# A change to a kernel

A Trainium2 kernel in raw Bass. Each change is traced through the code before it is run; then its result is given, and at the end why.

## The inputs

The reference program's inputs, by name, type and shape:

~~~text
x: float32 [128, 128, 256]
adj: int32 [128, 128, 128]
L0_gnn_W_fc: float32 [32, 256]
L0_gnn_W_attn: float32 [1, 64]
L1_gnn_attn_w: float32 [3, 512]
L1_gnn_attn_b: float32 [3]
L1_gnn_W1: float32 [3, 256, 1024]
L1_gnn_b1: float32 [3, 1024]
L1_gnn_W2: float32 [3, 1024, 256]
L1_gnn_b2: float32 [3, 256]
L1_gnn_g1: float32 [3, 256]
L1_gnn_beta1: float32 [3, 256]
L1_gnn_g2: float32 [3, 256]
L1_gnn_beta2: float32 [3, 256]
~~~

## The kernel

This version passes the check below. Parts that the changes do not touch are left out, as marked.

~~~python
from contextlib import ExitStack
import concourse.bass as bass
from concourse import mybir
ALU = mybir.AluOpType
ACT = mybir.ActivationFunctionType
AX = mybir.AxisListType.X
F32 = mybir.dt.float32
F32R = mybir.dt.float32r
BF16 = mybir.dt.bfloat16
I32 = mybir.dt.int32
P = 128
T = 4
EPS = 1e-5
SLOPE = 0.2
BIG = 2.0 ** 100
class Step:
    def __init__(self, s, off=0, off0=0):
        self.s, self.off, self.off0 = s, off, off0
    def nth(self, unit, per=1, j=None):
        return unit * per + (per if j is None else j) + self.off * per
    def nth0(self, group, per=1, j=None):
        return group * per + (per if j is None else j) + self.off0 * per
def build(nc, x, adj, w_fc, w_attn0, attn_w, attn_b, w1, b1, w2, b2, g1, beta1, g2, beta2, out):
    B, N, D = x.shape
    L = w1.shape[0]
    F = w1.shape[2]
    O = w_fc.shape[0]
    K1 = D // P
    C = F // P
    G = B // T
    CH = 8
    PER = L * CH
    FILL = 7
    U = L * G
    assert N == P and K1 == 2 and C == 8 and L == 3 and G % CH == 0
    def layer(n):
        return n % PER // CH
    def group(n):
        return n // PER * CH + n % CH
# ... lines 40 to 42 left out
    xs_u = nc.dram_tensor("x_scratch", (L * G, P, T, D), F32, kind="Internal").ap()
    r_u = nc.dram_tensor("r_scratch", (G, P, T, D), F32, kind="Internal").ap()
    m_u = nc.dram_tensor("m_scratch", (G, P, T, P // 2), I32, kind="Internal").ap()
    ctx = ExitStack()
    with ctx:
        def sb(name, shape, dt=F32):
            return ctx.enter_context(nc.sbuf_tensor(name, shape, dt))
        def sem(name):
            return ctx.enter_context(nc.semaphore(name))
# ... lines 52 to 70 left out
        neg_half = sb("neg_half", [P, T])
# ... lines 72 to 92 left out
        rinv = sb("rinv", [P, T])
        st1 = sb("st1", [P, T, 6])
        mv1 = sb("mv1", [P, T, 2])
        ve1 = sb("ve1", [P, T])
        rs1 = sb("rs1", [P, T])
        nm1 = sb("nm1", [P, T])
        st2 = sb("st2", [P, T, 6])
        mv2 = sb("mv2", [P, T, 2])
        ve2 = sb("ve2", [P, T])
        rs2 = sb("rs2", [P, T])
        nm2 = sb("nm2", [P, T])
        xin = [sb(f"xin{i}", [P, T, D]) for i in range(2)]
        h0 = [sb(f"h0_{i}", [P, T, D]) for i in range(2)]
# ... lines 106 to 113 left out
        rinv0 = sb("rinv0", [P, T])
        st3 = sb("st3", [P, T, 6])
        mv3 = sb("mv3", [P, T, 2])
        ve3 = sb("ve3", [P, T])
        rs3 = sb("rs3", [P, T])
        nm3 = sb("nm3", [P, T])
        st4 = sb("st4", [P, T, 6])
        mv4 = sb("mv4", [P, T, 2])
        ve4 = sb("ve4", [P, T])
        rs4 = sb("rs4", [P, T])
        nm4 = sb("nm4", [P, T])
        HC = C // 2
        raw1 = [xb, [ub, vb]]
        raw2 = [hb, [xo, elu_r]]
        bank = [ctx.enter_context(nc.psum_tensor(f"bank{i}", [P, 512], F32)) for i in range(4)]
        ps_y = bank[2:4]
        turn = [0, 1, 2, 3, 0, 2, 1, 3]
        ps_s = ctx.enter_context(nc.psum_tensor("ps_s", [P, T * P], F32))
        ps_s0 = ctx.enter_context(nc.psum_tensor("ps_s0", [P, T * P], F32))
        ps_u = [ctx.enter_context(nc.psum_tensor(f"ps_u{i}", [P, 512], F32)) for i in range(2)]
# ... lines 134 to 139 left out
        v_ps = sem("v_ps")
        pro = sem("pro")
        w_hi_ready = sem("w_hi_ready")
        w_ready = sem("w_ready")
        b1_ready = sem("b1_ready")
        adj_in = sem("adj_in")
# ... lines 146 to 167 left out
        st1_ready = sem("st1_ready")
        mv1_ready = sem("mv1_ready")
        ve1_ready = sem("ve1_ready")
        rs1_ready = sem("rs1_ready")
        nm1_ready = sem("nm1_ready")
        z_ready = sem("z_ready")
        h_scaled = sem("h_scaled")
# ... lines 175 to 182 left out
        ff2_done = sem("ff2_done")
        v_done = sem("v_done")
        st2_ready = sem("st2_ready")
        mv2_ready = sem("mv2_ready")
        ve2_ready = sem("ve2_ready")
        rs2_ready = sem("rs2_ready")
        nm2_ready = sem("nm2_ready")
        z2_ready = sem("z2_ready")
        xo_scaled = sem("xo_scaled")
# ... lines 192 to 207 left out
        st3_ready = sem("st3_ready")
        mv3_ready = sem("mv3_ready")
        ve3_ready = sem("ve3_ready")
        rs3_ready = sem("rs3_ready")
        nm3_ready = sem("nm3_ready")
        x_made = sem("x_made")
        st4_ready = sem("st4_ready")
        mv4_ready = sem("mv4_ready")
        ve4_ready = sem("ve4_ready")
        rs4_ready = sem("rs4_ready")
        nm4_ready = sem("nm4_ready")
        h0_ready = sem("h0_ready")
        def live(u):
            return 0 <= u < U
        def early_step(v):
            return v - FILL if v < CH else 2 + L * (v - CH)
# ... lines 224 to 227 left out
        def early(s):
            return stage_of.get(s, {}).get(0)
        def middle(s):
            return stage_of.get(s, {}).get(1)
        def late(s):
            return stage_of.get(s, {}).get(2)
        def end(s):
            return stage_of.get(s, {}).get(3)
        XO_IDLE = 5
        def ahead(v):
            return v > CH
        def only_middle(s):
            return middle(s) is not None and early(s) is None and late(s) is None
        def residual_x(v):
            return xin[1] if v < CH else xin[0]
        def made(v):
            return xo if v < XO_IDLE else xin[1] if v < CH else h0[v % 2]
        def low_done(eng, st, s, c):
            eng.wait_ge(g_lo_ready, st.nth(s, C, c + 1))
        def pick(units, st, u):
            if isinstance(st.off, int):
                return units[u]
            return units[bass.ds(st.off0 + u, 1)].rearrange("o n t d -> (o n) t d")
        def steps(eng, body, rest, s_rest):
            for s in range(-FILL, PER):
                if s == s_rest:
                    rest()
                body(Step(s))
            n = G // CH - 2
            with eng.Fori(0, n) as i:
                i = nc.s_assert_within(i, 0, n - 1, skip_runtime_bounds_check_because="the loop ends before n")
                for s in range(PER, 2 * PER):
                    body(Step(s, i * PER, i * CH))
            for s in range(U - PER, U + 2):
                body(Step(s))
        def all_graphs(row):
            return row.unsqueeze(1).to_broadcast((P, T, D))
        def affine(eng, st, u):
            l = layer(u)
            last = l == L - 1
            eng.wait_ge(z2_ready, st.nth(u))
            eng.tensor_tensor(xo[:, :, :], xo[:, :, :], all_graphs(g2_row[:, l, :]), ALU.mult).then_inc(xo_scaled, 1)
            eng.wait_ge(xo_scaled, st.nth(u))
            eng.tensor_tensor(xo[:, :, :], xo[:, :, :], all_graphs(beta2_row[:, l, :]),
                              ALU.add).then_inc(xo_shifted if last else xo_ready, 1)
        def residual(eng, st, u):
            if layer(u) == L - 1:
                eng.wait_ge(xo_shifted, st.nth0(group(u)))
                eng.wait_ge(r_in, 16 * st.nth0(group(u)))
                eng.tensor_tensor(xo[:, :, :], xo[:, :, :], xin[1][:, :, :], ALU.add).then_inc(xo_ready, 1)
        block = ctx.enter_context(nc.Block())
        @block.sync
        def _(sp):
            def spread(v):
                return v.partition_broadcast(P)
# ... lines 283 to 291 left out
            def raw_weights(l):
                if l >= 2:
                    sp.wait_ge(w_hi_ready, 2 * K1 * (l - 1))
                    sp.wait_ge(w_ready, 2 * K1 * (l - 1))
                    sp.wait_ge(b1_ps, l - 1)
                for k in range(K1):
                    sp.dma_start(raw1[l % 2][k].rearrange("p t d -> p (t d)"),
                                 w1[l, k * P:(k + 1) * P, :]).then_inc(w_in[l], 16)
                    sp.dma_start(raw2[l % 2][k][:, :, :], w2[l].rearrange("(c p) d -> p c d", p=P)[
                        :, k * HC:(k + 1) * HC, :]).then_inc(w_in[l], 16)
            def rest():
                raw_weights(2)
                sp.wait_ge(w_ready, 2 * K1 * 2)
                sp.wait_ge(w_hi_ready, 2 * K1 * 2)
                sp.dma_start(xo[:, 0:L, :], spread(b2)).then_inc(rows_in, 16)
                sp.dma_start(bb_row[:, :, :], spread(beta1)).then_inc(rows_in, 16)
                sp.dma_start(aw_row[:, :, :], spread(attn_w)).then_inc(rows_in, 16)
                sp.dma_start(ab_col[:, :], spread(attn_b)).then_inc(rows_in, 16)
                sp.dma_start(g1_row[:, :, :], spread(g1)).then_inc(rows_in, 16)
                sp.dma_start(g2_row[:, :, :], spread(g2)).then_inc(rows_in, 16)
                sp.dma_start(beta2_row[:, :, :], spread(beta2)).then_inc(rows_in, 16)
            raw_weights(0)
            raw_weights(1)
            def body(st):
                s = st.s
                v0, v1, v2, v3 = early(s), middle(s), late(s), end(s)
                if v3 is not None and v3 < CH:
                    sp.wait_ge(x1_ready, st.nth0(v3))
                    sp.dma_start(pick(r_u, st, v3), elu_r[:, :, :]).then_inc(r_out, 16)
                if v0 is not None and not ahead(v0):
                    if v0:
                        sp.wait_ge(h0_ready, st.nth0(v0 - 1))
                    sp.dma_start(xin[0][:, :, :], pick(x_u, st, v0)).then_inc(xin_in, 16)
                if v2 is not None and v2 <= XO_IDLE:
                    if v2:
                        sp.wait_ge(x1_ready, st.nth0(v2 - 1))
# ... lines 328 to 332 left out
                if live(s + 3):
                    if live(s + 2):
                        sp.wait_ge(scores_ready, st.nth(s + 2))
                    sp.dma_start(m1[(s + 3) % 2][:, :, :].bitcast(I32), pick(m_u, st, group(s + 3))).then_inc(m_in, 16)
                    if layer(s + 3) == 0 and (group(s + 3) < CH or group(s + 3) == G - 1):
                        sp.wait_ge(h_out, 16 * st.nth0(group(s + 3)))
                    if live(s + 1):
# ... lines 340 to 342 left out
                if live(s - 2):
                    if s >= PER and live(s + 4) and layer(s + 4) == 0 and group(s + 4) % CH == CH - 1:
                        sp.wait_ge(h_out, 16 * st.nth0(group(s + 4)))
                    sp.wait_ge(xo_ready, st.nth(s - 2))
                    l, g = layer(s - 2), group(s - 2)
                    dst = pick(out_u, st, g) if l == L - 1 else pick(xs_u, st, (l + 1) * G + g)
                    sp.dma_start(dst, xo[:, :, :]).then_inc(y_out, 16)
                if live(s - 1) and layer(s - 1) == L - 1:
                    sp.dma_start(xin[1][:, :, :], pick(r_u, st, group(s - 1))).then_inc(r_in, 16)
                if v0 is not None:
# ... lines 353 to 355 left out
                    sp.dma_start(adj_i[:, :, :], pick(adj_u, st, v0)).then_inc(adj_in, 16)
                if v3 is not None:
                    sp.wait_ge(r_out, 16 * st.nth0(v3))
                    sp.wait_ge(m_out, 16 * st.nth0(v3))
                    sp.wait_ge(x_made, st.nth0(v3))
                    sp.dma_start(pick(xs_u, st, v3), made(v3)[:, :, :]).then_inc(h_out, 16)
                if v2 is not None and XO_IDLE < v2 < CH:
                    sp.wait_ge(h_out, 16 * st.nth0(v2 - 1))
                    sp.dma_start(xin[1][:, :, :], pick(x_u, st, v2)).then_inc(xr_in, 16)
                if v1 is not None:
                    sp.wait_ge(masks_ready, st.nth0(v1))
                    sp.dma_start(pick(m_u, st, v1), m_new[:, :, :].bitcast(I32)).then_inc(m_out, 16)
                if v2 is not None and v2 >= CH:
                    sp.wait_ge(x1_ready, st.nth0(v2))
                    sp.dma_start(pick(r_u, st, v2), elu_r[:, :, :]).then_inc(r_out, 16)
                v = early(s + 1)
                if v is not None and ahead(v):
                    sp.dma_start(xin[0][:, :, :], pick(x_u, st, v)).then_inc(xin_in, 16)
            steps(sp, body, rest, -FILL + 1)
# ... lines 375 to 379 left out
        def _(pe):
# ... lines 381 to 385 left out
            def bias_shift(l):
                pe.wait_ge(w_in[l], 16 * 2 * K1)
                if l == 2:
                    pe.wait_ge(b1_ready, 1)
                for c in range(C):
                    for k in range(K1):
                        mm = pe.matmul(bank[0][:, l * C + c:l * C + c + 1],
                                       raw1[l % 2][k].rearrange("p t d -> p (t d)")[:, c * P:(c + 1) * P],
                                       beta1_col[:, l, k:k + 1], start=(k == 0), stop=(k == K1 - 1))
                mm.then_inc(b1_ps, 1)
# ... lines 396 to 398 left out
            def score_rows(scores, mask, dot, done):
                for t in range(T):
                    pe.matmul(scores[:, t * P:(t + 1) * P], dot[:, 1, t:t + 1].to_broadcast((P, P)), ident[:, :],
                              is_transpose=True, start=(t == 0), stop=True, skip_group_check=True)
                pe.matmul(scores[:, :], ident_b[:, :], mask.rearrange("p t m -> p (t m)"),
                          start=False, stop=True, skip_group_check=True).then_inc(done, 1)
            def turn_weights(dst, done):
                for t in range(T):
                    mm = pe.transpose(dst[:, t * P:(t + 1) * P], e1[:, t, :], ident[:, :])
                mm.then_inc(done, 1)
            def aggregate(weights, rows, done):
                for t in range(T):
                    pe.matmul(ps_u[t // 2][:, t % 2 * D:(t % 2 + 1) * D], weights[:, t, :], rows[:, t, :],
                              start=True, stop=True).then_inc(done, 1)
            def body(st):
# ... lines 414 to 416 left out
                def hidden(c):
# ... lines 418 to 423 left out
                    if c == 0:
                        pe.wait_ge(zt_hi_ready, st.nth(s, K1))
                        pe.wait_ge(zt_lo_ready, st.nth(s))
                    if bank[turn[c]] in ps_y and c < 4 and live(s - 1):
                        pe.wait_ge(v_done, st.nth(s - 1, 2, turn[c] - 1))
                    if c >= 4:
                        low_done(pe, st, s, turn[:4].index(turn[c]))
# ... lines 431 to 437 left out
                def second(r):
# ... lines 439 to 442 left out
                    for c in range(C):
# ... lines 444 to 446 left out
                        for n, (g, w) in enumerate(((g_hi, w2_hi), (g_hi, w2_lo), (g_lo, w2_hi))):
                            mm = pe.matmul(y, g[:, c, r * P:(r + 1) * P], w[:, l, c, :],
                                           start=(c == 0 and n == 0), stop=(c == C - 1 and n == 2))
                    mm.then_inc(ff2_done, 1)
                hidden(0)
# ... lines 452 to 470 left out
                if v1 is not None:
                    pe.wait_ge(dots0_ready, st.nth0(v1, 2 * T))
                    pe.wait_ge(masks0_ready, st.nth0(v1))
                    if v1:
                        pe.wait_ge(et0_ready, st.nth0(v1 - 1))
                    score_rows(ps_s0, m0[:, :, :], dots0, scores0_ready)
                for c in range(4, C):
                    hidden(c)
                if live(s + 1):
                    pe.wait_ge(z_ready, st.nth(s + 1))
                    for k in range(K1):
                        for t in range(T):
                            mm = pe.transpose(ps_u[k][:, t * P:(t + 1) * P], ub[:, t, k * P:(k + 1) * P], ident[:, :])
                    mm.then_inc(zt_ps, 1)
                second(0)
                second(1)
                if v2 is not None:
                    pe.wait_ge(et0_ready, st.nth0(v2))
                    if live(s + 1):
                        pe.wait_ge(zt_lo_ready, st.nth(s + 1))
                    elif late(s - 1) is not None:
                        pe.wait_ge(elu_parts, st.nth0(late(s - 1)))
                    aggregate(et0, h0[v2 % 2], agg0_done)
                second(2)
                if live(s + 2):
                    pe.wait_ge(e_ready, st.nth(s + 2))
                    turn_weights(ps_s, et_ps)
                second(3)
            steps(pe, body, lambda: bias_shift(2), -FILL + 2)
        @block.scalar
        def _(act):
            def high_halves(l):
                act.wait_ge(w_in[l], 16 * 2 * K1)
                for k in range(K1):
                    act.activation(w1_hi[:, l, k, :], raw1[l % 2][k].rearrange("p t d -> p (t d)"), ACT.Copy,
                                   scale=g1_col[:, l, k:k + 1]).then_inc(w_hi_ready, 1)
                    act.activation(w2_hi[:, l, k * HC:(k + 1) * HC, :], raw2[l % 2][k][:, :, :],
                                   ACT.Copy).then_inc(w_hi_ready, 1)
            act.wait_ge(const_in, 16 * 5)
            high_halves(0)
            high_halves(1)
            act.wait_ge(w_ready, 2 * K1 * 2)
            act.wait_ge(b1_ready, 1)
            def exps(scores, cols):
                for t in range(T):
                    src = scores[:, t * P:(t + 1) * P]
                    act.activation(e1[:, t, :], src, ACT.Exp, bias=cols[:, 0, t:t + 1])
                    a = act.activation(src, src, ACT.Exp, bias=cols[:, 1, t:t + 1], scale=SLOPE)
                return a
            def normed(dst, src, rs, nm, function):
                for t in range(T):
                    a = act.activation(dst[:, t, :], src[:, t, :], function, bias=nm[:, t:t + 1], scale=rs[:, t:t + 1])
                return a
            def body(st):
                s = st.s
                v0, v1, v2, v3 = early(s), middle(s), late(s), end(s)
                def turned0():
                    if v2 is not None:
                        act.wait_ge(et0_ps, st.nth0(v2))
                        if v2:
                            act.wait_ge(agg0_done, st.nth0(v2 - 1, T))
                        act.activation(et0.rearrange("p t m -> p (t m)"), ps_s0[:, :], ACT.Copy).then_inc(et0_ready, 1)
                def first_norm():
                    if live(s + 1):
                        act.wait_ge(nm1_ready, st.nth(s + 1))
                        normed(ub, ub, rs1, nm1, ACT.Identity).then_inc(z_ready, 1)
                if live(s):
                    for c in range(C):
                        act.wait_ge(ff1_done, st.nth(s, C, c + 1))
                        block_in = bank[turn[c]][:, :]
                        bias = b1_eff[:, layer(s), c:c + 1]
                        act.activation(g_hi[:, c, :], block_in, ACT.Gelu, bias=bias).then_inc(g_hi_ready, 1)
                        act.wait_ge(g_hi_ready, st.nth(s, C, c + 1))
                        act.activation(block_in, block_in, ACT.Gelu, bias=bias).then_inc(gelu_done, 1)
                        if c == 1:
                            turned0()
                        if c == 4:
                            first_norm()
                else:
                    turned0()
                    first_norm()
                if live(s + 1):
                    act.wait_ge(zt_ps, st.nth(s + 1))
                    for k in range(K1):
                        act.activation(zt_hi[:, k, :], ps_u[k][:, :], ACT.Copy).then_inc(zt_hi_ready, 1)
                if live(s + 2):
                    act.wait_ge(cc_ready, st.nth(s + 2))
                    exps(ps_s, cc).then_inc(e12_ready, 1)
                if live(s - 1):
                    act.wait_ge(nm2_ready, st.nth(s - 1))
                    if live(s - 2):
                        act.wait_ge(y_out, 16 * st.nth(s - 2))
                    else:
                        act.wait_ge(h_out, 16 * XO_IDLE)
                    normed(xo, vb, rs2, nm2, ACT.Identity).then_inc(z2_ready, 1)
                if v3 is not None:
                    act.wait_ge(nm3_ready, st.nth0(v3))
                    normed(made(v3), elu_r, rs3, nm3, ACT.Relu).then_inc(x_made, 1)
                if v2 is not None:
                    act.wait_ge(rinv0_ready, st.nth0(v2))
                    if v2:
                        act.wait_ge(r_out, 16 * st.nth0(v2 - 1))
                        act.wait_ge(x_made, st.nth0(v2 - 1))
                    if live(s - 1):
                        act.wait_ge(z2_ready, st.nth(s - 1))
                    for t in range(T):
                        if t % 2 == 0:
                            act.wait_ge(agg0_done, st.nth0(v2, T, t + 2))
                        src = ps_u[t // 2][:, t % 2 * D:(t % 2 + 1) * D]
                        act.activation(elu_e[:, t, :], src, ACT.Exp, scale=rinv0[:, t:t + 1])
                        a = act.activation(elu_r[:, t, :], src, ACT.Relu, scale=rinv0[:, t:t + 1])
                    a.then_inc(elu_parts, 1)
                if live(s + 2):
                    act.wait_ge(et_ps, st.nth(s + 2))
                    if live(s + 1):
                        act.wait_ge(agg_done, st.nth(s + 1, T))
                    act.activation(et.rearrange("p t m -> p (t m)"), ps_s[:, :], ACT.Copy).then_inc(et_ready, 1)
                if v0 is not None:
                    act.wait_ge(nm4_ready, st.nth0(v0))
                    if v0 >= 2:
                        act.wait_ge(agg0_done, st.nth0(v0 - 2, T))
                    if v0 >= CH + 2:
                        act.wait_ge(h_out, 16 * st.nth0(v0 - 2))
                    normed(h0[v0 % 2], xin[0], rs4, nm4, ACT.Relu).then_inc(h0_ready, 1)
                if v1 is not None:
                    act.wait_ge(cc0_ready, st.nth0(v1))
                    if live(s + 2):
                        act.wait_ge(et_ps, st.nth(s + 2))
                    exps(ps_s0, cc0).then_inc(e12_0_ready, 1)
            steps(act, body, lambda: high_halves(2), -FILL + 2)
        @block.vector
        def _(dve):
            done = [0]
            def link(ins):
                done[0] += 1
                ins.then_inc(pro, 1)
                dve.wait_ge(pro, done[0])
            link(dve.memset(neg_half[:, :], -0.5))
            dve.wait_ge(const_in, 16 * 5)
            dve.wait_ge(v_ps, 1)
            link(dve.tensor_copy(v_row.rearrange("p a d -> p (a d)"), ps_s[:, :]))
            def low_halves(l):
                dve.wait_ge(w_in[l], 16 * 2 * K1)
                for k in range(K1):
                    dve.wait_ge(w_hi_ready, 2 * (K1 * l + k) + 1)
                    dve.scalar_tensor_tensor(out=w1_lo[:, l, k, :], in0=raw1[l % 2][k].rearrange("p t d -> p (t d)"),
                                             scalar=g1_col[:, l, k:k + 1], in1=w1_hi[:, l, k, :].bitcast(F32),
                                             op0=ALU.mult, op1=ALU.subtract).then_inc(w_ready, 1)
                    dve.wait_ge(w_hi_ready, 2 * (K1 * l + k) + 2)
                    dve.tensor_tensor(w2_lo[:, l, k * HC:(k + 1) * HC, :], raw2[l % 2][k][:, :, :],
                                      w2_hi[:, l, k * HC:(k + 1) * HC, :].bitcast(F32),
                                      ALU.subtract).then_inc(w_ready, 1)
            def biases(l0, l1):
                dve.wait_ge(b1_ps, l1)
                dve.tensor_tensor(b1_eff[:, l0:l1, :].rearrange("p l c -> p (l c)"), bank[0][:, l0 * C:l1 * C],
                                  b1_col[:, l0:l1, :].rearrange("p l c -> p (l c)"), ALU.add).then_inc(b1_ready, 1)
            def rest():
                low_halves(2)
                biases(2, L)
                dve.wait_ge(rows_in, 16 * 7)
                link(dve.tensor_tensor(bb_row[:, :, :], bb_row[:, :, :], xo[:, 0:L, :], ALU.add))
            dve.wait_ge(ident_ready, 3)
            low_halves(0)
            low_halves(1)
            biases(0, 2)
            def branch_biases(nth, u, scores, sm, dot, cols, per_head, steps_sem, ready):
                dve.tensor_reduce(sm[:, 0, :], scores.rearrange("p (t m) -> p t m", t=T), AX, ALU.max)
                if per_head is None:
                    dve.tensor_copy(sm[:, 1, :], dot[:, 0, :]).then_inc(steps_sem, 1)
                else:
                    dve.tensor_scalar(sm[:, 1, :], dot[:, 0, :], per_head, None, ALU.add).then_inc(steps_sem, 1)
                dve.wait_ge(steps_sem, nth(u, 3, 1))
                dve.tensor_tensor(sm[:, 2, :], sm[:, 0, :], sm[:, 1, :], ALU.add).then_inc(steps_sem, 1)
                dve.wait_ge(steps_sem, nth(u, 3, 2))
                dve.scalar_tensor_tensor(out=sm[:, 3, :], in0=sm[:, 2, :], scalar=SLOPE, in1=sm[:, 2, :],
                                         op0=ALU.mult, op1=ALU.max).then_inc(steps_sem, 1)
                dve.wait_ge(steps_sem, nth(u, 3, 3))
                dve.tensor_tensor(cols[:, 0, :], sm[:, 1, :], sm[:, 3, :], ALU.subtract)
                dve.scalar_tensor_tensor(out=cols[:, 1, :], in0=sm[:, 1, :], scalar=SLOPE, in1=sm[:, 3, :],
                                         op0=ALU.mult, op1=ALU.subtract).then_inc(ready, 1)
            def weights(nth, u, scores, rs, ri, e12, e_done, r_done):
                dve.wait_ge(e12, nth(u))
                for t in range(T):
                    ins = dve.scalar_tensor_tensor(out=e1[:, t, :], in0=e1[:, t, :], scalar=1.0,
                                                   in1=scores[:, t * P:(t + 1) * P], op0=ALU.mult, op1=ALU.max,
                                                   accum_out=rs[:, t:t + 1])
                ins.then_inc(e_done, 1)
                dve.wait_ge(e_done, nth(u))
                dve.reciprocal(ri[:, :], rs[:, :]).then_inc(r_done, 1)
            def row_dots(nth, u, dot, rows, vec, ready, graphs=range(T)):
                for t in graphs:
                    for j in range(2):
                        if t:
                            dve.wait_ge(ready, nth(u, 2 * T, 2 * t + j - 1))
                        dve.tensor_tensor_reduce(junk[:, j, :], rows[:, t, :], vec(j), 1.0, 0.0,
                                                 ALU.mult, ALU.add, dot[:, j, t:t + 1]).then_inc(ready, 1)
            def statistics(rows, st_t, ready):
                for t in range(T):
                    ins = dve.bn_stats(st_t[:, t, :], rows[:, t, :])
                ins.then_inc(ready, 1)
            def variance(nth, u, st_t, mv, ve, mv_ready, ve_ready):
                for t in range(T):
                    ins = dve.bn_aggr(mv[:, t, :], st_t[:, t, :])
                ins.then_inc(mv_ready, 1)
                dve.wait_ge(mv_ready, nth(u))
                dve.tensor_scalar(ve[:, :], mv[:, :, 1], EPS, None, ALU.add).then_inc(ve_ready, 1)
            def shift(nth, u, mv, rs, nm, rs_ready, nm_ready):
                dve.wait_ge(rs_ready, nth(u))
                dve.scalar_tensor_tensor(out=nm[:, :], in0=mv[:, :, 0], scalar=-1.0, in1=rs[:, :],
                                         op0=ALU.mult, op1=ALU.mult).then_inc(nm_ready, 1)
            def body(st):
                s = st.s
                v0, v1, v2, v3 = early(s), middle(s), late(s), end(s)
                def g_low(c):
                    if live(s):
                        dve.wait_ge(gelu_done, st.nth(s, C, c + 1))
                        dve.tensor_tensor(g_lo[:, c, :], bank[turn[c]][:, :], g_hi[:, c, :].bitcast(F32),
                                          ALU.subtract).then_inc(g_lo_ready, 1)
                def first_biases():
                    if v1 is not None:
                        dve.wait_ge(scores0_ready, st.nth0(v1))
                        branch_biases(st.nth0, v1, ps_s0, small0, dots0, cc0, None, max0_steps, cc0_ready)
                def second_statistics():
                    if live(s - 1):
                        dve.wait_ge(v_done, st.nth(s - 1, 2))
                        statistics(vb, st2, st2_ready)
                        dve.wait_ge(st2_ready, st.nth(s - 1))
                def second_variance():
                    if live(s - 1):
                        variance(st.nth, s - 1, st2, mv2, ve2, mv2_ready, ve2_ready)
                def second_shift():
                    if live(s - 1):
                        shift(st.nth, s - 1, mv2, rs2, nm2, rs2_ready, nm2_ready)
                if live(s - 1):
                    dve.wait_ge(h_ready, st.nth(s - 1))
                    if live(s - 2):
                        dve.wait_ge(z2_ready, st.nth(s - 2))
                    if late(s - 1) is not None:
                        dve.wait_ge(x1_ready, st.nth0(late(s - 1)))
                    for r in range(2):
                        dve.wait_ge(ff2_done, st.nth(s - 1, T, 2 * r + 2))
                        dve.tensor_tensor(vb[:, 2 * r:2 * r + 2, :], ps_y[r].rearrange("p (t d) -> p t d", d=D),
                                          hb[(s - 1) % 2][:, 2 * r:2 * r + 2, :], ALU.add).then_inc(v_done, 1)
                second_statistics()
                g_low(0)
                second_variance()
                if live(s + 1):
                    dve.wait_ge(rinv_ready, st.nth(s + 1))
                    if live(s):
                        dve.wait_ge(h_ready, st.nth(s))
                        dve.wait_ge(zt_ps, st.nth(s))
                    if live(s + 2):
                        dve.wait_ge(dots_ready, st.nth(s + 2, 2 * T))
                    if early(s - 1) is not None:
                        dve.wait_ge(dots0_ready, st.nth0(early(s - 1), 2 * T))
                    for t in range(T):
                        if t % 2 == 0:
                            dve.wait_ge(agg_done, st.nth(s + 1, T, t + 2))
                        ins = dve.scalar_tensor_tensor(
                            out=ub[:, t, :], in0=ps_u[t // 2][:, t % 2 * D:(t % 2 + 1) * D],
                            scalar=rinv[:, t:t + 1], in1=xb[(s + 1) % 2][:, t, :], op0=ALU.mult, op1=ALU.add)
                    ins.then_inc(u_done, 1)
                    dve.wait_ge(u_done, st.nth(s + 1))
                    statistics(ub, st1, st1_ready)
                    dve.wait_ge(st1_ready, st.nth(s + 1))
                g_low(1)
                if live(s + 1):
                    variance(st.nth, s + 1, st1, mv1, ve1, mv1_ready, ve1_ready)
                    shift(st.nth, s + 1, mv1, rs1, nm1, rs1_ready, nm1_ready)
                if live(s + 2):
                    dve.wait_ge(scores_ready, st.nth(s + 2))
                    if live(s + 1):
                        dve.wait_ge(e12_ready, st.nth(s + 1))
                    l2 = layer(s + 2)
                    branch_biases(st.nth, s + 2, ps_s, small, dots[s % 2], cc, ab_col[:, l2:l2 + 1], max_steps, cc_ready)
                g_low(2)
                g_low(3)
                second_shift()
                g_low(4)
                if v3 is not None:
                    shift(st.nth0, v3, mv3, rs3, nm3, rs3_ready, nm3_ready)
                g_low(5)
                if v0 is not None:
                    dve.wait_ge(xin_in, 16 * st.nth0(v0))
                    statistics(xin[0], st4, st4_ready)
                    dve.wait_ge(st4_ready, st.nth0(v0))
                g_low(6)
                if v0 is not None:
                    variance(st.nth0, v0, st4, mv4, ve4, mv4_ready, ve4_ready)
                g_low(7)
                if live(s + 1):
                    for k in range(K1):
                        dve.wait_ge(zt_hi_ready, st.nth(s + 1, K1, k + 1))
                        ins = dve.tensor_tensor(zt_lo[:, k, :], ps_u[k][:, :], zt_hi[:, k, :].bitcast(F32),
                                                ALU.subtract)
                    ins.then_inc(zt_lo_ready, 1)
                if only_middle(s):
                    first_biases()
                if live(s + 2):
                    weights(st.nth, s + 2, ps_s, rsum, rinv, e12_ready, e_ready, rinv_ready)
                if not only_middle(s):
                    first_biases()
                if live(s + 3):
                    dve.wait_ge(x_in, 16 * st.nth(s + 3))
                    if live(s + 1):
                        dve.wait_ge(h_scaled, st.nth(s + 1))
                        dve.wait_ge(zt_ps, st.nth(s + 1))
                    l3 = layer(s + 3)
                    row_dots(st.nth, s + 3, dots[(s + 3) % 2], xb[(s + 3) % 2],
                             lambda j: aw_row[:, l3, j * D:(j + 1) * D], dots_ready, range(T // 2))
                if v0 is not None:
                    shift(st.nth0, v0, mv4, rs4, nm4, rs4_ready, nm4_ready)
                if live(s + 3):
                    row_dots(st.nth, s + 3, dots[(s + 3) % 2], xb[(s + 3) % 2],
                             lambda j: aw_row[:, l3, j * D:(j + 1) * D], dots_ready, range(T // 2, T))
                if v2 is not None:
                    dve.wait_ge(elu_parts, st.nth0(v2))
                    dve.scalar_tensor_tensor(out=elu_e.rearrange("p t d -> p (t d)"),
                                             in0=elu_e.rearrange("p t d -> p (t d)"), scalar=1.0,
                                             in1=elu_r.rearrange("p t d -> p (t d)"),
                                             op0=ALU.min, op1=ALU.add).then_inc(elu_sum, 1)
                    dve.wait_ge(elu_sum, st.nth0(v2))
                    if v2 < CH:
                        dve.wait_ge(xr_in, 16 * st.nth0(v2))
                    dve.scalar_tensor_tensor(out=elu_r.rearrange("p t d -> p (t d)"),
                                             in0=elu_e.rearrange("p t d -> p (t d)"), scalar=-1.0,
                                             in1=residual_x(v2).rearrange("p t d -> p (t d)"),
                                             op0=ALU.add, op1=ALU.add).then_inc(x1_ready, 1)
                    dve.wait_ge(x1_ready, st.nth0(v2))
                    statistics(elu_r, st3, st3_ready)
                    dve.wait_ge(st3_ready, st.nth0(v2))
                    dve.tensor_copy(spare[:, 2:2 + T], neg_half[:, :])
                    variance(st.nth0, v2, st3, mv3, ve3, mv3_ready, ve3_ready)
                if v1 is not None:
                    weights(st.nth0, v1, ps_s0, rsum0, rinv0, e12_0_ready, e0_ready, rinv0_ready)
                if v0 is not None:
                    dve.wait_ge(h0_ready, st.nth0(v0))
                    if live(s + 3):
                        dve.wait_ge(dots_ready, st.nth(s + 3, 2 * T))
                    row_dots(st.nth0, v0, dots0, h0[v0 % 2], lambda j: v_row[:, j, :], dots0_ready)
                    dve.wait_ge(adj_in, 16 * st.nth0(v0))
                    if v0:
                        dve.wait_ge(m_out, 16 * st.nth0(v0 - 1))
                    dve.tensor_tensor(m_new[:, :, :], adj_i[:, :, :], eye_i[:, :].unsqueeze(1).to_broadcast((P, T, P)),
                                      ALU.add).then_inc(masks_sum, 1)
                if s - 2 == U - 1:
                    affine(dve, st, s - 2)
                    residual(dve, st, s - 2)
            steps(dve, body, rest, -FILL + 2)
        @block.gpsimd
        def _(pool):
            pool.memset(ident[:, :], 0.0).then_inc(zeroed, 1)
            pool.memset(ident_b[:, :], 0.0).then_inc(zeroed, 1)
            pool.wait_ge(zeroed, 2)
            for m in (ident, ident_b):
                pool.affine_select(out=m[:, :], in_=m[:, :], compare_op=ALU.not_equal, fill=1.0, base=0,
                                   pattern=[[-1, P]], channel_multiplier=1).then_inc(ident_ready, 1)
            pool.wait_ge(ident_ready, 2)
            pool.tensor_copy(eye_i[:, :], ident[:, :]).then_inc(ident_ready, 1)
            pool.wait_ge(ident_ready, 3)
            def take_waits(j):
                pool.tensor_tensor(spare[:, j:j + 1], neg_half[:, 0:1], neg_half[:, 0:1], ALU.mult)
            def inverse_root(nth, u, ve, rs, ve_ready, rs_ready):
                pool.wait_ge(ve_ready, nth(u))
                pool.tensor_tensor(rs[:, :], ve[:, :], neg_half[:, :], ALU.pow).then_inc(rs_ready, 1)
            def body(st):
                s = st.s
                v0, v1, v2 = early(s), middle(s), late(s)
                if live(s - 2) and s - 2 < U - 1:
                    affine(pool, st, s - 2)
                if live(s - 1):
                    inverse_root(st.nth, s - 1, ve2, rs2, ve2_ready, rs2_ready)
                if live(s + 1):
                    inverse_root(st.nth, s + 1, ve1, rs1, ve1_ready, rs1_ready)
                if live(s - 2) and s - 2 < U - 1:
                    residual(pool, st, s - 2)
                if live(s + 1):
                    l = layer(s + 1)
                    pool.wait_ge(z_ready, st.nth(s + 1))
                    if live(s - 1):
                        pool.wait_ge(v_done, st.nth(s - 1, 2))
                    h = hb[(s + 1) % 2]
                    pool.tensor_tensor(h[:, :, :], ub[:, :, :], all_graphs(g1_row[:, l, :]), ALU.mult).then_inc(h_scaled, 1)
                if live(s + 1):
                    pool.wait_ge(h_scaled, st.nth(s + 1))
                    pool.tensor_tensor(h[:, :, :], h[:, :, :], all_graphs(bb_row[:, l, :]), ALU.add).then_inc(h_ready, 1)
                if v0 is not None:
                    inverse_root(st.nth0, v0, ve4, rs4, ve4_ready, rs4_ready)
                if v1 is not None:
                    pool.wait_ge(masks_sum, st.nth0(v1))
                    take_waits(1)
                    pool.tensor_scalar(m_new[:, :, :], m_new[:, :, :], 0.0, -BIG,
                                       ALU.is_le, ALU.mult).then_inc(masks_ready, 1)
                if v0 is not None:
                    pool.wait_ge(adj_in, 16 * st.nth0(v0))
                    if v0:
                        pool.wait_ge(scores0_ready, st.nth0(v0 - 1))
                    take_waits(0)
                    pool.tensor_scalar(m0[:, :, :], adj_i[:, :, :], 0.0, -BIG,
                                       ALU.is_equal, ALU.mult).then_inc(masks0_ready, 1)
                if v2 is not None:
                    inverse_root(st.nth0, v2, ve3, rs3, ve3_ready, rs3_ready)
            steps(pool, body, lambda: None, -FILL + 1)
_INS = ["x", "adj", "L0_gnn_W_fc", "L0_gnn_W_attn", "L1_gnn_attn_w", "L1_gnn_attn_b", "L1_gnn_W1", "L1_gnn_b1",
        "L1_gnn_W2", "L1_gnn_b2", "L1_gnn_g1", "L1_gnn_beta1", "L1_gnn_g2", "L1_gnn_beta2"]
def kernel(**inputs):
    import numpy as np
    import concourse.bacc as bacc
    from concourse import mybir as mb
    from concourse.bass_utils import run_bass_kernel_spmd
    nc = bacc.Bacc("TRN2", target_bir_lowering=False, num_devices=1, dynamic_dma_scratch_size=1024)
    arrays, args = {}, []
    for name in _INS:
        a = np.ascontiguousarray(inputs[name])
        arrays[f"in_{name}"] = a
        args.append(nc.dram_tensor(f"in_{name}", a.shape, mb.dt.from_np(a.dtype), kind="ExternalInput").ap())
    out = nc.dram_tensor("out", inputs["x"].shape, mb.dt.float32, kind="ExternalOutput").ap()
    build(nc, *args, out)
    r = run_bass_kernel_spmd(nc, [arrays], core_ids=[0])
    return r.results[0]["out"]
~~~

## The check

Each version is built for the chip and then run in the instruction-level simulator with its race detector on. The run must end, and the outputs must be finite and agree with the reference within bounds. A version can fail by a data race, a semaphore race, a deadlock, NaN or inf, wrong values, a read of memory that it has not written, or a refusal by the build. The simulator fills memory that was never written with NaN and refuses most reads of bytes that still belong to an earlier tile.

## Change 1, to the kernel above

~~~diff
--- before.py
+++ after.py
@@ -668,10 +668,11 @@
                 for t in range(T):
                     ins = dve.bn_stats(st_t[:, t, :], rows[:, t, :])
                 ins.then_inc(ready, 1)
-            def variance(nth, u, st_t, mv, ve, mv_ready, ve_ready):
+            def moments(st_t, mv, mv_ready):
                 for t in range(T):
                     ins = dve.bn_aggr(mv[:, t, :], st_t[:, t, :])
                 ins.then_inc(mv_ready, 1)
+            def variance(nth, u, mv, ve, mv_ready, ve_ready):
                 dve.wait_ge(mv_ready, nth(u))
                 dve.tensor_scalar(ve[:, :], mv[:, :, 1], EPS, None, ALU.add).then_inc(ve_ready, 1)
             def shift(nth, u, mv, rs, nm, rs_ready, nm_ready):
@@ -697,10 +698,8 @@
                         dve.wait_ge(st2_ready, st.nth(s - 1))
                 def second_variance():
                     if live(s - 1):
-                        variance(st.nth, s - 1, st2, mv2, ve2, mv2_ready, ve2_ready)
-                def second_shift():
-                    if live(s - 1):
-                        shift(st.nth, s - 1, mv2, rs2, nm2, rs2_ready, nm2_ready)
+                        moments(st2, mv2, mv2_ready)
+                        variance(st.nth, s - 1, mv2, ve2, mv2_ready, ve2_ready)
                 if live(s - 1):
                     dve.wait_ge(h_ready, st.nth(s - 1))
                     if live(s - 2):
@@ -713,7 +712,6 @@
                                           hb[(s - 1) % 2][:, 2 * r:2 * r + 2, :], ALU.add).then_inc(v_done, 1)
                 second_statistics()
                 g_low(0)
-                second_variance()
                 if live(s + 1):
                     dve.wait_ge(rinv_ready, st.nth(s + 1))
                     if live(s):
@@ -734,21 +732,21 @@
                     statistics(ub, st1, st1_ready)
                     dve.wait_ge(st1_ready, st.nth(s + 1))
                 g_low(1)
-                if live(s + 1):
-                    variance(st.nth, s + 1, st1, mv1, ve1, mv1_ready, ve1_ready)
-                    shift(st.nth, s + 1, mv1, rs1, nm1, rs1_ready, nm1_ready)
                 if live(s + 2):
                     dve.wait_ge(scores_ready, st.nth(s + 2))
                     if live(s + 1):
                         dve.wait_ge(e12_ready, st.nth(s + 1))
                     l2 = layer(s + 2)
                     branch_biases(st.nth, s + 2, ps_s, small, dots[s % 2], cc, ab_col[:, l2:l2 + 1], max_steps, cc_ready)
+                if live(s + 1):
+                    moments(st1, mv1, mv1_ready)
+                    variance(st.nth, s + 1, mv1, ve1, mv1_ready, ve1_ready)
                 g_low(2)
                 g_low(3)
-                second_shift()
+                if live(s + 1):
+                    shift(st.nth, s + 1, mv1, rs1, nm1, rs1_ready, nm1_ready)
+                second_variance()
                 g_low(4)
-                if v3 is not None:
-                    shift(st.nth0, v3, mv3, rs3, nm3, rs3_ready, nm3_ready)
                 g_low(5)
                 if v0 is not None:
                     dve.wait_ge(xin_in, 16 * st.nth0(v0))
@@ -756,7 +754,7 @@
                     dve.wait_ge(st4_ready, st.nth0(v0))
                 g_low(6)
                 if v0 is not None:
-                    variance(st.nth0, v0, st4, mv4, ve4, mv4_ready, ve4_ready)
+                    moments(st4, mv4, mv4_ready)
                 g_low(7)
                 if live(s + 1):
                     for k in range(K1):
@@ -764,6 +762,12 @@
                         ins = dve.tensor_tensor(zt_lo[:, k, :], ps_u[k][:, :], zt_hi[:, k, :].bitcast(F32),
                                                 ALU.subtract)
                     ins.then_inc(zt_lo_ready, 1)
+                if v0 is not None:
+                    variance(st.nth0, v0, mv4, ve4, mv4_ready, ve4_ready)
+                if live(s - 1):
+                    shift(st.nth, s - 1, mv2, rs2, nm2, rs2_ready, nm2_ready)
+                if v3 is not None:
+                    shift(st.nth0, v3, mv3, rs3, nm3, rs3_ready, nm3_ready)
                 if only_middle(s):
                     first_biases()
                 if live(s + 2):
@@ -800,7 +804,8 @@
                     statistics(elu_r, st3, st3_ready)
                     dve.wait_ge(st3_ready, st.nth0(v2))
                     dve.tensor_copy(spare[:, 2:2 + T], neg_half[:, :])
-                    variance(st.nth0, v2, st3, mv3, ve3, mv3_ready, ve3_ready)
+                    moments(st3, mv3, mv3_ready)
+                    variance(st.nth0, v2, mv3, ve3, mv3_ready, ve3_ready)
                 if v1 is not None:
                     weights(st.nth0, v1, ps_s0, rsum0, rinv0, e12_0_ready, e0_ready, rinv0_ready)
                 if v0 is not None:
@@ -837,13 +842,14 @@
                 s = st.s
                 v0, v1, v2 = early(s), middle(s), late(s)
                 if live(s - 2) and s - 2 < U - 1:
+                    if live(s - 1):
+                        pool.wait_ge(v_done, st.nth(s - 1, 2))
                     affine(pool, st, s - 2)
+                    residual(pool, st, s - 2)
+                if live(s + 1):
+                    inverse_root(st.nth, s + 1, ve1, rs1, ve1_ready, rs1_ready)
                 if live(s - 1):
                     inverse_root(st.nth, s - 1, ve2, rs2, ve2_ready, rs2_ready)
-                if live(s + 1):
-                    inverse_root(st.nth, s + 1, ve1, rs1, ve1_ready, rs1_ready)
-                if live(s - 2) and s - 2 < U - 1:
-                    residual(pool, st, s - 2)
                 if live(s + 1):
                     l = layer(s + 1)
                     pool.wait_ge(z_ready, st.nth(s + 1))
@@ -854,8 +860,6 @@
                 if live(s + 1):
                     pool.wait_ge(h_scaled, st.nth(s + 1))
                     pool.tensor_tensor(h[:, :, :], h[:, :, :], all_graphs(bb_row[:, l, :]), ALU.add).then_inc(h_ready, 1)
-                if v0 is not None:
-                    inverse_root(st.nth0, v0, ve4, rs4, ve4_ready, rs4_ready)
                 if v1 is not None:
                     pool.wait_ge(masks_sum, st.nth0(v1))
                     take_waits(1)
@@ -868,6 +872,8 @@
                     take_waits(0)
                     pool.tensor_scalar(m0[:, :, :], adj_i[:, :, :], 0.0, -BIG,
                                        ALU.is_equal, ALU.mult).then_inc(masks0_ready, 1)
+                if v0 is not None:
+                    inverse_root(st.nth0, v0, ve4, rs4, ve4_ready, rs4_ready)
                 if v2 is not None:
                     inverse_root(st.nth0, v2, ve3, rs3, ve3_ready, rs3_ready)
             steps(pool, body, lambda: None, -FILL + 1)
~~~

### Trace

1. Hunks in order.
- `variance` is split. `moments(st_t, mv, mv_ready)` issues the four `bn_aggr`; `variance(nth, u, mv, ve, ...)` waits and writes `ve`.
- `second_variance` calls both, and `second_shift` is removed.
- `second_variance()` leaves its place after `g_low(0)`.
- Variance and shift for s+1 leave the place before `branch_biases`. Moments and variance now follow it, and the shift follows `g_low(3)` (mv1, ve1, rs1, nm1).
- `second_variance()` now follows that shift. Shift v3 leaves `g_low(4)`.
- For v0, only moments stays before `g_low(7)`. After zt_lo come variance v0, shift s-1 and shift v3.
- The v2 block calls both helpers.
- Pool: `affine` gets a `v_done` wait in front, `residual` follows it at once, and the ve1 root goes before the ve2 root.
- Pool: the ve4 root moves behind the m_new and m0 masks.

2. Names and calls. The call sites of `moments` are (st2, mv2), (st1, mv1), (st4, mv4) and (st3, mv3); each is paired with a `variance` of six arguments. No call of `second_shift` remains. All tiles and engines are as before: DVE on SBUF, pool on SBUF. Each semaphore still gets one increment per unit: mv2_ready and ve2_ready in `second_variance`, nm2_ready in the shift under the same `live(s - 1)`, and mv4_ready, ve4_ready and nm4_ready once per v0.

3. Is a statistic read before it is complete? The Trainium skill says a Vector read after write needs a semaphore. `second_statistics` waits `st2_ready` at `nth(s - 1)`, long before the moved `bn_aggr`. st1 and st4 have the same wait. `variance` waits `mv_ready` before reading `mv[:, :, 1]`. Each shift comes later on the same queue, so mv is complete, and it waits `rs_ready`. Closed.

4. Is mv or ve overwritten too early? Take mv2 at s=5, unit 4. Its last reader is shift unit 3, after zt_lo in step 4 on DVE; act waits `nm2_ready` = 4 before giving `z2_ready` = 4, and DVE step 5 waits that value at its top. ve2 of unit 3 was read by pool before `rs2_ready` = 4, which that shift waited for. mv3: shift v3 still precedes the v2 block's moments, so unit v3's moments survive. mv4: shift v0 precedes the next v0. mv1: shift s+1 is in the same step as its moments. Closed.

5. Are rs or nm overwritten under act? rs2 unit s-1: pool has passed `affine`'s `z2_ready` at `nth(s - 2)` in that step. When s-2 = U-1, s-1 is not live. nm2 unit s-1: the DVE top waited z2_ready(s-2). rs1 unit s+1: pool waited z_ready(s) in step s-1. nm1 unit s+1: DVE waits `zt_ps` at `nth(s)`, and the PE transposes waited z_ready(s). rs3 unit v2: `ve3_ready` follows `elu_parts` of v2, which act gives after `x_made` of v2-1. nm3 of v3: DVE saw elu_parts of v3, behind x_made of v3-1. rs4: ve4(v0) comes after DVE's wait on h0_ready(v0-1). All closed.

6. Can the new pool wait `pool.wait_ge(v_done, st.nth(s - 1, 2))` stop everything? At s=2 it wants 4, the two adds of DVE step 2. Those need h_ready = 2 (pool step 0), z2_ready = 1 (act step 1), ff2_done (PE step 1) and possibly x1_ready of late(1) (DVE step 1). None needs pool step 2. At s=1, live(-1) is false and the wait is skipped. At s=U it wants 2U, given at DVE step U, where live(U-1) holds. At s=U+1 pool skips the branch, and DVE performs `affine`. Middle step s=30 has the same shape, and the Fori offset comes through `nth`. No cycle.

7. Does DVE's shift s+1 wait on pool work that waits on DVE? rs1 needs affine(s-2): z2_ready(s-2) from act step s-1. Then residual: r_in for unit s-2, issued by SP in step s-1 after xo_ready(s-3), which is pool step s-1. Then ve1, issued by DVE before `g_low(2)`. The ve1 root stands ahead of the ve2 root, and that matters: DVE gives ve2 only after shift s+1. With the old pool order pool would wait ve2 while DVE waited rs1. The swap closes it.

8. Act's `first_norm` stands after c=4 and waits nm1. DVE needs gelu_done up to c=3 first, which act has given. PE hidden c=4 needs the low part of c=0, and DVE does that at `g_low(0)`. `branch_biases(s+2)` now precedes ve1 and waits scores_ready(s+2). The PE lines issuing those scores are omitted; the printed transposes waiting z_ready(s+1) stand after hidden(4..7), so no printed line makes the scores need nm1. e12_ready(s+1) comes from act step s-1. No cycle in the printed lines.

9. Shift s-1 after zt_lo: rs2 needs ve2, given before `g_low(4)`, and pool has nothing else between but the ve1 root. Act asks nm2 only after gelu 7, zt_hi and e12. Its e12 wait needs cc_ready(s+2), issued earlier by `branch_biases`. zt_lo needs zt_hi_ready, which act gives before waiting nm2. Closed. Shift v3 needs rs3 of v3, pool's last work of the prior step. SP waits x_made(v3) later, and xr_in(v2) for v2 of 6 or 7 follows h_out; neither is needed by shift v3.

10. Does the moved ve4 root create a cycle? Pool now first needs z_ready(s+1), h_scaled, masks_sum(v1), adj_in(v0) and scores0_ready(v0-1). masks_sum(v1) is from an earlier DVE step. In the fill, v0=3 at s=-4: scores0 of graph 2 is awaited by `first_biases`, already ahead of shift v0. For v0=8 at s=2 it is old. adj_in(v0) from SP needs, among others, scores_ready(s+2), xo_ready(s-2) (first in pool's step) and lines 353 to 355, which are omitted. DVE reaches variance v0 without any of it, and shift v0 is behind `x_in` of s+3, which SP issues before adj. Only the omitted waits could matter; no printed line ties adj_in(v0) to h0_ready(v0).

11. The m_new mask no longer has ve4 before it but keeps `masks_sum`; m0 keeps adj_in, scores0 and `take_waits(0)`. xo: `residual` still waits xo_shifted and r_in, and act overwrites xo only after y_out(s-2). xin[1] is reloaded only after xo_ready(s-2). No new race.

12. Weighing: no fault found. The riskiest change is the later ve2 against the rs1 wait across DVE and pool, closed by `inverse_root(st.nth, s + 1, ve1, ...)` now preceding the ve2 root. Residual doubt lies in the omitted PE and SP lines. The forecast is a pass.

Verdict before the run: it passes the check (chance of passing: 88 in 100).

### Result

The version failed with a data race.

~~~text
RaceCondition: Single-core race (core 0)
READ(neg_half) without proper synchronization with prior op WRITE(neg_half) which is DVE instruction #1, but this READ is only synchronized with DVE instructions through #0.
Prior Instruction I-21820 : DVE Memset out=[dt.float32@neg_half_set:[[4, 128], [1, 4]]] mode=Const constant=3204448256  update:S[pro]++1
Current Instruction I-31798 :  PL TensorTensor wait:S[adj_in]>=16 out=[dt.float32@spare_set:[[6, 128], [1, 1]]] in=[dt.float32@neg_half_set:[[4, 128], [1, 1]], dt.float32@neg_half_set:[[4, 128], [1, 1]]] op=AluOpType.mult 
~~~

## Trying a fix

The message says that a pool TensorTensor behind `adj_in` >= 16, writing one column of `spare`, reads `neg_half` unordered with DVE instruction #1, the memset that increments `pro`. It is `take_waits(0)` for v0=0, s=-7: its only new wait there is for the adjacency DMA, which shows nothing of DVE beyond #0. Before the change, the ve4 root stood ahead of the masks, and its `ve4_ready` >= 1 followed the memset in DVE order. Moving that root behind `take_waits(0)` removed the cover; steps 10 and 11 looked at the move but not at `neg_half`. Pool needs the memset's completion before its first read. One wait for `pro` >= 1 before the loop supplies it for every `take_waits` and root, and keeps the moved root where the change wants it.

~~~diff
--- before.py
+++ after.py
@@ -834,4 +834,5 @@
             pool.tensor_copy(eye_i[:, :], ident[:, :]).then_inc(ident_ready, 1)
             pool.wait_ge(ident_ready, 3)
+            pool.wait_ge(pro, 1)
             def take_waits(j):
                 pool.tensor_tensor(spare[:, j:j + 1], neg_half[:, 0:1], neg_half[:, 0:1], ALU.mult)
~~~

The memset is the first `link`, has no printed wait before it, and gives `pro` = 1, so pool cannot block there on anything it supplies. Later increments of `pro` follow the counted one through `link`'s own wait, so the new wait should bring no semaphore race. `take_waits(1)` and all roots are covered too. The remaining risk is a second fault in the reordered DVE and pool work, or in left-out SP and PE waits. Chance of passing: 88 in 100.

The patched version passed the check.

The pass confirms that ordering Pool's loop behind the memset removes the reported race, and no second fault appeared; the patched version was not run on a chip. It cures the fault rather than quieting the check. It gives up only the freedom of Pool's loop to begin before that one memset ends; every reordering of the change stays. The other printed reader of `neg_half`, DVE's `tensor_copy` into `spare`, already follows `link`'s wait, so no further place needs mending.

## Why change 1 failed

The deciding rule comes from the message and the Trainium skill's "Trainium Architecture — The Big Picture", by which engines synchronise only through semaphores: a read needs a wait that reaches its writer, even when its value is unused. Before the change, the wait in the ve4 root gave that order to the masks behind it.

On a chip the two accesses are truly unordered, but the product goes only to `spare`, which no printed line reads. The first root reading `neg_half` still waits `ve4_ready`. So wrong output is unlikely (not run).

The trace in hindsight. Step 11 went wrong: "m0 keeps adj_in, scores0 and `take_waits(0)`", then "No new race". It listed `take_waits(0)` beside the waits without opening it. Its body is a `tensor_tensor` that reads `neg_half` and waits for nothing, and for v0=0 the scores0 wait is absent.

Step 10 examined the moved ve4 root only for cycles. It tried v0=3 and v0=8, not v0=0 at s=-7, and did not ask what the wait on `ve4_ready` had been ordering for the instructions after it. `early_step(0)` gives -7, the memset is on DVE, and Pool's prologue has no wait on `pro` before the patched version; all of that is printed.

Step 9 also misnames a semaphore: act waits `cc_ready` and then raises `e12_ready`. It has no e12 wait. Step 10 is also wrong that "DVE reaches variance v0 without any of it". Where those units are live, DVE has by then waited `scores_ready` of s+2, and its zt_lo work waits `zt_hi_ready` of s+1, which lies behind `z_ready` of s+1. Neither slip decided the run. Step 12's choice of riskiest change, the ve2 and rs1 order, passed over this read.

To carry over. When an instruction containing a cross-engine wait is moved later on its queue, list every operand read or written by the instructions it used to precede, constants and dummy operands included. Look at every trip, the first included, where `if v0:` guards drop out.
